# A change to a kernel

A Trainium2 kernel in Tile. Each change is traced through the code before it is run; then its result is given, and at the end why.

## The inputs

From the reference program:

~~~python
kernel_name = 'mk_adaln_d1_jaxref_r4_bb4f68'
~~~

The reference program's inputs, by name, type and shape:

~~~text
L0_attn_x: float32 [8, 2048, 256]
L0_attn_Wq: float32 [256, 1024]
L0_attn_Wk: float32 [256, 1024]
L0_attn_Wv: float32 [256, 1024]
L0_attn_Wo: float32 [1024, 256]
L0_attn_Wa: float32 [256, 16]
L0_attn_ba: float32 [16]
L0_ffn_gate_W: float32 [256, 8]
L0_ffn_gate_b: float32 [8]
L0_ffn_expert_W: float32 [8, 256, 256]
L0_ffn_expert_b: float32 [8, 256]
L0_c: float32 [8, 256]
L0_wmod: float32 [256, 1536]
~~~

## The kernel

This version passes the check below.

~~~python
from contextlib import ExitStack
import concourse.bass as bass
import concourse.tile as tile
from concourse import mybir
from concourse.masks import make_identity
from concourse._compat import with_exitstack
F32 = mybir.dt.float32
AF = mybir.ActivationFunctionType
ALU = mybir.AluOpType
AX = mybir.AxisListType
P = 128
C = 128
G = 2
GT = G * C
DH = 64
LN_EPS = 1e-5
ATTN_EPS = 1e-6
DECAY_SHIFT = 2.0
W_MIN = 0.1
SCORE_MIN = 1e-4
TOP_K = 2
@with_exitstack
def adaln_block_kernel(
    ctx: ExitStack,
    tc: tile.TileContext,
    x: bass.AP,
    wq: bass.AP,
    wk: bass.AP,
    wv: bass.AP,
    wo: bass.AP,
    wa: bass.AP,
    ba: bass.AP,
    gate_w: bass.AP,
    gate_b: bass.AP,
    expert_w: bass.AP,
    expert_b: bass.AP,
    c: bass.AP,
    wmod: bass.AP,
    out: bass.AP,
):
    nc = tc.nc
    B, N, D = x.shape
    F = wq.shape[1]
    H = F // DH
    NP = H // 2
    KD = D // P
    E = gate_w.shape[1]
    NG = N // GT
    cpool = ctx.enter_context(tc.tile_pool(name="cpool", bufs=1))
    psum = ctx.enter_context(tc.tile_pool(name="psum", bufs=2, space=bass.MemoryType.PSUM))
    dram = ctx.enter_context(tc.tile_pool(name="dram", bufs=3, space=bass.MemoryType.DRAM))
    def mm_tile(name):
        return psum.tile([P, 512], F32, tag="mm", name=name, bufs=3)
    def sm_tile(name):
        return psum.tile([P, 4, C], F32, tag="sm", name=name, bufs=2)
    def sc_tile(name):
        return psum.tile([P, 4, C], F32, tag="sc", name=name, bufs=3)
    nc.scalar.preload_act_table_set("natural_log_exp_and_others")
    ident = cpool.tile([P, P], F32, tag="ident", name="ident")
    make_identity(nc, ident)
    ones = cpool.tile([P, P], F32, tag="ones", name="ones")
    nc.gpsimd.memset(ones, 1.0)
    sel = cpool.tile([P, 2, 32], F32, tag="sel", name="sel")
    nc.gpsimd.memset(sel, 0.0)
    for u in range(2):
        for q in range(2):
            nc.gpsimd.memset(sel[q * DH : (q + 1) * DH, u, 2 * q + u : 2 * q + u + 1], 1.0)
    firsts = cpool.tile([P, G, E], F32, tag="firsts", name="firsts")
    for e in range(E):
        nc.vector.memset(firsts[:, :, e : e + 1], float(E - e))
    c_sb = cpool.tile([B, D], F32, tag="c_sb", name="c_sb")
    nc.sync.dma_start(out=c_sb, in_=c)
    wgate_sb = cpool.tile([P, KD, 2, D], F32, tag="wgate_sb", name="wgate_sb")
    wmod_v = wmod.rearrange("(k p) (n s d) -> p k n s d", p=P, n=2, d=D)
    for k in range(KD):
        nc.scalar.dma_start(out=wgate_sb[:, k], in_=wmod_v[:, k, :, 2, :])
    def weights(ap, cols, name, eng):
        t = cpool.tile([P, ap.shape[0] // P, cols], F32, tag=name, name=name)
        eng.dma_start(out=t, in_=ap.rearrange("(k p) f -> p k f", p=P))
        return t
    silu = cpool.tile([B, D], F32, tag="silu", name="silu")
    nc.vector.tensor_scalar(silu, c_sb, -80.0, None, ALU.max)
    nc.scalar.activation(silu, silu, AF.Exp, scale=-1.0)
    nc.vector.tensor_scalar(silu, silu, 1.0, None, ALU.add)
    nc.vector.reciprocal(silu, silu)
    nc.vector.tensor_mul(silu, silu, c_sb)
    pt = mm_tile("pt_silu")
    for k in range(KD):
        nc.tensor.transpose(pt[:, k * B : (k + 1) * B], silu[:, k * P : (k + 1) * P], ident[:B, :B])
    siluT = cpool.tile([P, KD, B], F32, tag="siluT", name="siluT")
    nc.vector.tensor_copy(siluT.rearrange("p k b -> p (k b)"), pt[:, : KD * B])
    modT = {}
    with tc.tile_pool(name="early", bufs=1) as early:
        wmod_sb = early.tile([P, KD, 4, D], F32, tag="wmod_sb", name="wmod_sb")
        for n in range(2):
            for k in range(KD):
                nc.scalar.dma_start(
                    out=wmod_sb[:, k, 2 * n : 2 * n + 2, :], in_=wmod_v[:, k, n, 0:2, :]
                )
        pm = mm_tile("pm_mod")
        for n, which in enumerate((0, 1, 3, 4)):
            t = cpool.tile([P, KD, B], F32, tag=f"modT{which}", name=f"modT{which}")
            modT[which] = t
            for half in range(KD):
                col = (n * KD + half) * B
                for k in range(KD):
                    nc.tensor.matmul(
                        pm[:, col : col + B],
                        wmod_sb[:, k, n, half * P : (half + 1) * P],
                        siluT[:, k, :],
                        start=(k == 0),
                        stop=(k == KD - 1),
                    )
            nc.vector.tensor_scalar(
                t.rearrange("p k b -> p (k b)"),
                pm[:, n * KD * B : (n + 1) * KD * B],
                float(n % 2),
                None,
                ALU.add,
            )
    wk2 = ctx.enter_context(tc.tile_pool(name="wk2", bufs=2))
    def load_x(b, g):
        xt = wk2.tile([P, G, D], F32, tag="xt", name=f"xt_{b}_{g}", bufs=4)
        nc.sync.dma_start(
            out=xt, in_=x[b, g * GT : (g + 1) * GT, :].rearrange("(c p) d -> p c d", p=P)
        )
        return xt
    wa_raw = weights(wa, H, "wa_raw", nc.scalar)
    wa_sb = cpool.tile([P, KD, 32], F32, tag="wa_sb", name="wa_sb")
    nc.gpsimd.memset(wa_sb, 0.0)
    bias_a = cpool.tile([G * 32, 1], F32, tag="bias_a", name="bias_a")
    nc.gpsimd.memset(bias_a, 0.0)
    for k in range(KD):
        nc.vector.tensor_copy(
            wa_sb[:, k, :H].rearrange("p (q j) -> p q j", q=2),
            wa_raw[:, k, :].rearrange("p (j q) -> p q j", q=2),
        )
    for r in range(2 * G):
        row = (r // 2) * 32 + (r % 2) * NP
        nc.sync.dma_start(
            out=bias_a[row : row + NP, :],
            in_=ba.rearrange("(j q o) -> q j o", q=2, o=1)[r % 2],
        )
    wq_sb = weights(wq, F, "wq_sb", nc.sync)
    wk_sb = weights(wk, F, "wk_sb", nc.scalar)
    wv_sb = weights(wv, F, "wv_sb", nc.sync)
    wo_sb = weights(wo, D, "wo_sb", nc.scalar)
    gate_sb = weights(gate_w, E, "gate_sb", nc.scalar)
    gateb_sb = cpool.tile([P, E], F32, tag="gateb_sb", name="gateb_sb")
    nc.sync.dma_start(out=gateb_sb, in_=gate_b.partition_broadcast(P))
    ew_sb = cpool.tile([P, KD, E, D], F32, tag="ew_sb", name="ew_sb")
    for k in range(KD):
        (nc.sync, nc.scalar)[k % 2].dma_start(
            out=ew_sb[:, k], in_=expert_w[:, k * P : (k + 1) * P, :].rearrange("e p f -> p e f")
        )
    eb_sb = cpool.tile([E, D], F32, tag="eb_sb", name="eb_sb")
    nc.sync.dma_start(out=eb_sb, in_=expert_b)
    nc.vector.tensor_scalar(bias_a, bias_a, DECAY_SHIFT, None, ALU.add)
    def gates(b):
        col = wk2.tile([P, KD, P], F32, tag="gcol", name=f"gcol_{b}", bufs=1)
        nc.gpsimd.tensor_copy(col, siluT[:, :, b : b + 1].to_broadcast([P, KD, P]))
        pg = mm_tile(f"pg_{b}")
        for n in range(2):
            for k in range(KD):
                nc.tensor.matmul(
                    pg[:, n * D : (n + 1) * D],
                    col[:, k, :],
                    wgate_sb[:, k, n, :],
                    start=(k == 0),
                    stop=(k == KD - 1),
                )
        sign = wk2.tile([P, 2 * D], F32, tag="low", name=f"gsign_{b}")
        nc.vector.tensor_scalar(sign, pg, 0.0, 2.0, ALU.is_ge, ALU.mult)
        ab = wk2.tile([P, 2 * D], F32, tag="low", name=f"gabs_{b}")
        nc.scalar.activation(ab, pg, AF.Abs)
        nc.vector.tensor_scalar(ab, ab, 0.25, None, ALU.max)
        gt = wk2.tile([P, 2 * D], F32, tag="gt", name=f"gt_{b}", bufs=2)
        nc.vector.scalar_tensor_tensor(gt, sign, 1.0, ab, ALU.subtract, ALU.mult)
        nc.vector.tensor_scalar(gt[:, D:], gt[:, D:], 1.0 / TOP_K, None, ALU.mult)
        return gt.rearrange("p (n d) -> p n d", n=2)
    def norm_stats(sides, tag):
        k = len(sides)
        mv = wk2.tile([P, 2 * G, 2], F32, tag="mv", name=f"mv_{tag}")
        for i, xt in enumerate(sides):
            for ch in range(G):
                st = wk2.tile([P, 6], F32, tag="st", name=f"st_{tag}_{i}_{ch}", bufs=4)
                nc.vector.bn_stats(st, xt[:, ch, :])
                nc.vector.bn_aggr(mv[:, i * G + ch, :], st)
        v = wk2.tile([P, 2 * G], F32, tag="lnv", name=f"lnv_{tag}")
        y = wk2.tile([P, 2 * G], F32, tag="lny", name=f"lny_{tag}")
        n = k * G
        nc.vector.tensor_scalar(v[:, :n], mv[:, :n, 1], LN_EPS, None, ALU.add)
        nc.scalar.activation(y[:, :n], v[:, :n], AF.Ln)
        nc.scalar.activation(y[:, :n], y[:, :n], AF.Exp, scale=-0.5)
        return sides, mv, v, y, n
    def norm_rows(stats, tag):
        sides, mv, v, y, n = stats
        t = wk2.tile([P, 2 * G], F32, tag="lnt", name=f"lnt_{tag}")
        nc.vector.tensor_mul(t[:, :n], v[:, :n], y[:, :n])
        nc.vector.tensor_mul(t[:, :n], t[:, :n], y[:, :n])
        nc.vector.tensor_scalar(t[:, :n], t[:, :n], -0.5, 1.5, ALU.mult, ALU.add)
        nc.vector.tensor_mul(y[:, :n], y[:, :n], t[:, :n])
        rows = []
        for i, xt in enumerate(sides):
            rows.append([])
            for ch in range(G):
                r = wk2.tile([P, D], F32, tag="lnn", name=f"lnn_{tag}_{i}_{ch}", bufs=4)
                at = i * G + ch
                nc.vector.tensor_scalar(
                    r, xt[:, ch, :], mv[:, at, 0:1], y[:, at : at + 1], ALU.subtract, ALU.mult
                )
                rows[-1].append(r)
        return rows
    def modulated(rows, b, shift, scale, tag):
        pn = mm_tile(f"pn_{tag}")
        for ch in range(G):
            for half in range(KD):
                nc.tensor.transpose(
                    pn[:, half * GT + ch * C : half * GT + (ch + 1) * C],
                    rows[ch][:, half * P : (half + 1) * P],
                    ident,
                )
        hT = wk2.tile([P, KD, GT], F32, tag=f"hT{shift}", name=f"hT_{tag}")
        for half in range(KD):
            nc.scalar.activation(
                hT[:, half, :],
                pn[:, half * GT : (half + 1) * GT],
                AF.Identity,
                bias=modT[shift][:, half, b : b + 1],
                scale=modT[scale][:, half, b : b + 1],
            )
        return hT
    def project(hT, nm, tag):
        w = wq_sb if nm == "q" else wk_sb
        r = wk2.tile([P, NP, GT], F32, tag=f"{nm}T", name=f"{nm}T_{tag}")
        yield r
        for jj in range(0, NP, 2):
            pp = mm_tile(f"p{nm}_{tag}_{jj}")
            for j in range(2):
                for k in range(KD):
                    nc.tensor.matmul(
                        pp[:, j * GT : (j + 1) * GT],
                        w[:, k, (jj + j) * P : (jj + j + 1) * P],
                        hT[:, k, :],
                        start=(k == 0),
                        stop=(k == KD - 1),
                    )
            low = wk2.tile([P, 2 * GT], F32, tag="low", name=f"low{nm}_{tag}_{jj}", bufs=2)
            high = r[:, jj : jj + 2, :].rearrange("p j t -> p (j t)")
            nc.scalar.activation(low, pp, AF.Relu, scale=-1.0)
            nc.scalar.activation(low, low, AF.Exp, scale=-1.0)
            nc.vector.scalar_tensor_tensor(high, pp, 0.0, low, ALU.max, ALU.add)
            yield
    R2 = G * 32
    def decays(hT, tag):
        pa = mm_tile(f"pa_{tag}")
        for k in range(KD):
            for ch in range(G):
                nc.tensor.matmul(
                    pa[ch * 32 : (ch + 1) * 32, :C],
                    wa_sb[:, k, :],
                    hT[:, k, ch * C : (ch + 1) * C],
                    start=(k == 0),
                    stop=(k == KD - 1),
                )
        y = wk2.tile([R2, C], F32, tag="ay", name=f"ay_{tag}", bufs=1)
        nc.vector.tensor_scalar(y, pa[:R2, :C], bias_a, 0.0, ALU.add, ALU.min)
        e = wk2.tile([R2, C], F32, tag="ae", name=f"ae_{tag}", bufs=1)
        nc.scalar.activation(e, pa[:R2, :C], AF.Abs, bias=bias_a)
        nc.scalar.activation(e, e, AF.Exp, scale=-1.0)
        nc.scalar.activation(e, e, AF.Ln, bias=1.0)
        nc.vector.tensor_sub(e, e, y)
        le = wk2.tile([R2, 2, C], F32, tag="le", name=f"le_{tag}", bufs=2)
        nc.vector.tensor_tensor_scan(le[:, 0, :], ones[:R2, :C], e, 0.0, ALU.mult, ALU.add)
        nc.scalar.activation(le[:, 1, :], le[:, 0, :], AF.Exp, scale=-1.0)
        led = dram.tile([2, R2, C], F32, tag="led", name=f"led_{tag}")
        nc.sync.dma_start(out=led.rearrange("n r t -> r n t"), in_=le)
        left = wk2.tile([R2, C], F32, tag="left", name=f"left_{tag}", bufs=1)
        nc.vector.tensor_scalar(left, le[:, 0, :], le[:, 0, C - 1 : C], None, ALU.subtract)
        nc.scalar.activation(left, left, AF.Exp)
        a = wk2.tile([R2, C], F32, tag="aa", name=f"aa_{tag}", bufs=1)
        nc.scalar.activation(a, e, AF.Exp, scale=-1.0)
        ad = dram.tile([H, G, C], F32, tag="ad", name=f"ad_{tag}")
        for ch in range(G):
            nc.sync.dma_start(out=ad[:, ch, :], in_=a[ch * 32 : ch * 32 + H, :])
        return le, left, led, ad
    def by_token(le, left, tag):
        pc = mm_tile(f"pc_{tag}")
        nc.tensor.transpose(pc[:, :R2], le[:, 0, :], ident[:R2, :R2])
        nc.tensor.transpose(pc[:, R2 : 2 * R2], left, ident[:R2, :R2])
        lt = wk2.tile([P, 2, G, 32], F32, tag="lt", name=f"lt_{tag}")
        nc.vector.tensor_copy(lt.rearrange("p n c r -> p (n c r)"), pc[:, : 2 * R2])
        return lt
    def spread_pairs(dst, src):
        for q in range(2):
            nc.sync.dma_start(
                out=dst[q * DH : (q + 1) * DH],
                in_=src[q * NP : (q + 1) * NP].partition_broadcast(DH),
            )
    def chunk_decays(led, lt, ch, tag):
        dec = wk2.tile([P, H, C], F32, tag="dec", name=f"dec_{tag}", bufs=2)
        nc.sync.dma_start(out=dec, in_=led[0, ch * 32 : ch * 32 + H, :].partition_broadcast(P))
        el = wk2.tile([P, NP, C], F32, tag="el", name=f"el_{tag}", bufs=2)
        spread_pairs(el, led[1, ch * 32 : ch * 32 + H, :])
        yield dec, el
        nc.gpsimd.affine_select(
            out=dec, in_=dec, compare_op=ALU.is_ge, fill=1e30, base=0,
            pattern=[[0, H], [1, C]], channel_multiplier=-1,
        )
        for h in range(H):
            nc.scalar.activation(
                dec[:, h, :], dec[:, h, :], AF.Exp, scale=-1.0, bias=lt[:, 0, ch, h : h + 1]
            )
            if h % 4 == 3:
                yield
    def key_sums(kT, ad, z, tag):
        at = wk2.tile([P, NP, GT], F32, tag="at", name=f"at_{tag}", bufs=1)
        spread_pairs(at, ad.rearrange("h c t -> h (c t)"))
        zz = wk2.tile([P, NP, GT], F32, tag="zz", name=f"zz_{tag}", bufs=1)
        z_new = wk2.tile([P, NP], F32, tag="z", name=f"z_{tag}")
        yield zz, z_new
        for j in range(NP):
            nc.vector.tensor_tensor_scan(
                zz[:, j, :],
                at[:, j, :],
                kT[:, j, :],
                0.0 if z is None else z[:, j : j + 1],
                ALU.mult,
                ALU.add,
            )
            if j % 2:
                nc.vector.tensor_copy(z_new[:, j - 1 : j + 1], zz[:, j - 1 : j + 1, GT - 1])
                yield
    def denominators(qT, zz, tag):
        pd = mm_tile(f"pd_{tag}")
        for u in range(2):
            for g in range(4):
                nc.tensor.matmul(
                    pd[g * 32 : (g + 1) * 32, :GT],
                    sel[:, u, :],
                    zz[:, 2 * g + u, :],
                    start=(u == 0),
                    stop=(u == 1),
                )
        rd = wk2.tile([P, GT], F32, tag="rd", name=f"rd_{tag}", bufs=1)
        nc.vector.tensor_scalar(rd, pd[:, :GT], ATTN_EPS, None, ALU.add)
        nc.vector.reciprocal(rd, rd)
        rdd = dram.tile([P, GT], F32, tag="rdd", name=f"rdd_{tag}")
        nc.sync.dma_start(out=rdd, in_=rd)
        rbs = []
        for ch in range(G):
            rb = wk2.tile([P, NP, C], F32, tag="rb", name=f"rb_{tag}_{ch}", bufs=2)
            for q in range(2):
                for u in range(2):
                    nc.sync.dma_start(
                        out=rb.rearrange("p (g u) t -> p g u t", u=2)[
                            q * DH : (q + 1) * DH, :, u, :
                        ],
                        in_=rdd.rearrange("(g r) t -> r g t", g=4)[
                            2 * q + u, :, ch * C : (ch + 1) * C
                        ].partition_broadcast(DH),
                    )
            rbs.append(rb)
        return rbs
    class Chunk:
        def __init__(self, cur, ch, S, last, gt, tag):
            self.xt, self.hT, self.qT, self.kT, self.lt = (
                cur.xt, cur.hT, cur.qT, cur.kT, cur.lt
            )
            self.dec, self.el = cur.dec_el[ch]
            self.whole, self.rb = cur.whole[ch], cur.rb[ch]
            self.ch, self.S, self.last, self.gt, self.tag = ch, S, last, gt, tag
            self.tok = slice(ch * C, (ch + 1) * C)
            self.oT = wk2.tile([P, NP, C], F32, tag="oT", name=f"oT_{tag}", bufs=1)
        def scores(self, half):
            sc = [sc_tile(f"sc_{self.tag}_{half}_{q}") for q in range(2)]
            for i in range(4):
                for q in range(2):
                    rows = slice(q * DH, (q + 1) * DH)
                    nc.tensor.matmul(
                        sc[q][:, i, :],
                        self.kT[rows, half * 4 + i, self.tok],
                        self.qT[rows, half * 4 + i, self.tok],
                        start=True,
                        stop=True,
                    )
            for q in range(2):
                w4 = self.dec[:, q * NP + half * 4 : q * NP + half * 4 + 4, :]
                nc.vector.tensor_mul(w4, sc[q], w4)
        def keys(self):
            if self.last:
                return
            self.kd = wk2.tile([P, H, DH], F32, tag="kd", name=f"kd_{self.tag}", bufs=1)
            for i in range(2):
                pk = mm_tile(f"pk_{self.tag}_{i}")
                for j in range(4):
                    nc.tensor.transpose(
                        pk[:, j * P : (j + 1) * P], self.kT[:, i * 4 + j, self.tok], ident
                    )
                nc.vector.tensor_mul(
                    self.kd[:, i * 8 : (i + 1) * 8, :].rearrange("p (j q) d -> p j q d", q=2),
                    pk.rearrange("p (j q d) -> p j q d", q=2, d=DH),
                    self.lt[:, 1, self.ch, :H]
                    .rearrange("p (q j) -> p j q", q=2)[:, i * 4 : i * 4 + 4, :]
                    .unsqueeze(3)
                    .to_broadcast([P, 4, 2, DH]),
                )
        def values(self, i):
            if i == 0:
                self.v = wk2.tile([P, F], F32, tag="v", name=f"v_{self.tag}")
            pv = mm_tile(f"pv_{self.tag}_{i}")
            for k in range(KD):
                nc.tensor.matmul(
                    pv,
                    self.hT[:, k, self.tok],
                    wv_sb[:, k, i * 512 : (i + 1) * 512],
                    start=(k == 0),
                    stop=(k == KD - 1),
                )
            nc.scalar.copy(self.v[:, i * 512 : (i + 1) * 512], pv)
        def outputs(self, half):
            po = sm_tile(f"po_{self.tag}_{half}")
            if self.S is not None:
                for i in range(4):
                    for q in range(2):
                        rows = slice(q * DH, (q + 1) * DH)
                        nc.tensor.matmul(
                            po[rows, i, :],
                            self.S[rows, half * 4 + i, :],
                            self.el[rows, half * 4 + i, :],
                            start=(i == 0),
                            stop=False,
                            skip_group_check=True,
                        )
            for i in range(4):
                for q in range(2):
                    j = half * 4 + i
                    h = 2 * j + q
                    nc.tensor.matmul(
                        po[q * DH : (q + 1) * DH, i, :],
                        self.v[:, h * DH : (h + 1) * DH],
                        self.dec[:, q * NP + j, :],
                        start=(self.S is None and i == 0),
                        stop=True,
                        skip_group_check=True,
                    )
            nc.vector.tensor_mul(
                self.oT[:, half * 4 : half * 4 + 4, :],
                po,
                self.rb[:, half * 4 : half * 4 + 4, :],
            )
        def state(self):
            if self.last:
                return None
            S_new = wk2.tile([P, NP, DH], F32, tag="S", name=f"S_{self.tag}")
            if self.S is not None:
                nc.gpsimd.tensor_mul(
                    S_new, self.S, self.whole.unsqueeze(2).to_broadcast([P, NP, DH])
                )
            ps = sm_tile(f"ps_{self.tag}").rearrange("p i t -> p (i t)").rearrange(
                "p (j d) -> p j d", d=DH
            )
            for j in range(NP):
                for q in range(2):
                    h = 2 * j + q
                    nc.tensor.matmul(
                        ps[q * DH : (q + 1) * DH, j, :],
                        self.kd[:, h, :],
                        self.v[:, h * DH : (h + 1) * DH],
                        start=True,
                        stop=True,
                    )
            if self.S is None:
                nc.vector.tensor_copy(S_new, ps)
            else:
                nc.vector.tensor_add(S_new, ps, S_new)
            return S_new
        def project(self):
            pw = mm_tile(f"pw_{self.tag}")
            for j in range(NP):
                nc.tensor.matmul(
                    pw[:, :D], self.oT[:, j, :], wo_sb[:, j, :], start=(j == 0), stop=(j == NP - 1)
                )
            dx = wk2.tile([P, D], F32, tag="dx", name=f"dx_{self.tag}", bufs=1)
            nc.vector.tensor_mul(dx, pw[:, :D], self.gt[:, 0, :])
            nc.gpsimd.tensor_add(self.xt[:, self.ch, :], self.xt[:, self.ch, :], dx)
    def routing(h2T, tag):
        pg = mm_tile(f"pgate_{tag}")
        for ch in range(G):
            for k in range(KD):
                nc.tensor.matmul(
                    pg[:, ch * E : (ch + 1) * E],
                    h2T[:, k, ch * C : (ch + 1) * C],
                    gate_sb[:, k, :],
                    start=(k == 0),
                    stop=(k == KD - 1),
                )
        def small(nm, cols=E):
            return wk2.tile([P, G, cols], F32, tag=f"r{nm}", name=f"r{nm}_{tag}")
        def wide(ap):
            return ap.to_broadcast([P, G, E])
        p, col, mark, taken, picked = (
            small("p"), small("col", 1), small("mark"), small("taken"), small("picked"),
        )
        nc.vector.tensor_add(
            p,
            pg[:, : G * E].rearrange("p (c e) -> p c e", c=G),
            gateb_sb.unsqueeze(1).to_broadcast([P, G, E]),
        )
        nc.vector.tensor_scalar(p, p, SCORE_MIN, None, ALU.max)
        nc.vector.tensor_reduce(col, p, AX.X, ALU.max)
        nc.vector.tensor_sub(p, p, wide(col))
        nc.scalar.activation(p, p, AF.Exp)
        comb = small("comb")
        yield comb
        nc.vector.tensor_reduce(col, p, AX.X, ALU.add)
        nc.vector.reciprocal(col, col)
        nc.vector.tensor_mul(p, p, wide(col))
        for n in range(TOP_K):
            left = p if n == 0 else mark
            if n:
                nc.vector.scalar_tensor_tensor(mark, picked, -2.0, p, ALU.mult, ALU.add)
            nc.vector.tensor_reduce(col, left, AX.X, ALU.max)
            nc.vector.tensor_tensor(mark, left, wide(col), ALU.is_equal)
            nc.vector.tensor_mul(mark, mark, firsts)
            nc.vector.tensor_reduce(col, mark, AX.X, ALU.max)
            one = picked if n == 0 else taken
            nc.vector.tensor_tensor(one, mark, wide(col), ALU.is_equal)
            if n:
                nc.vector.tensor_add(picked, picked, taken)
            yield
        nc.vector.scalar_tensor_tensor(comb, p, W_MIN, picked, ALU.max, ALU.mult)
        nc.vector.tensor_reduce(col, comb, AX.X, ALU.add)
        nc.vector.reciprocal(col, col)
        nc.vector.tensor_mul(comb, comb, wide(col))
        yield
    def experts(xt, h2T, comb, gt, b, g, tag):
        acc = wk2.tile([P, G, D], F32, tag="acc", name=f"acc_{tag}")
        pt = mm_tile(f"pct_{tag}")
        for ch in range(G):
            nc.tensor.transpose(pt[:E, ch * C : (ch + 1) * C], comb[:, ch, :], ident)
        combT = wk2.tile([E, GT], F32, tag="combT", name=f"combT_{tag}")
        nc.vector.tensor_copy(combT, pt[:E, :GT])
        yield
        pb = mm_tile(f"pb_{tag}")
        for ch in range(G):
            nc.tensor.matmul(
                pb[:, ch * D : (ch + 1) * D],
                combT[:, ch * C : (ch + 1) * C],
                eb_sb,
                start=True,
                stop=True,
            )
        nc.scalar.copy(acc.rearrange("p c d -> p (c d)"), pb)
        yield
        for ch in range(G):
            for ee in range(0, E, 2):
                pz = mm_tile(f"pz_{tag}_{ch}_{ee}")
                for k in range(KD):
                    nc.tensor.matmul(
                        pz,
                        h2T[:, k, ch * C : (ch + 1) * C],
                        ew_sb[:, k, ee : ee + 2, :].rearrange("p e f -> p (e f)"),
                        start=(k == 0),
                        stop=(k == KD - 1),
                    )
                for e in range(2):
                    nc.vector.scalar_tensor_tensor(
                        acc[:, ch, :],
                        pz[:, e * D : (e + 1) * D],
                        comb[:, ch, ee + e : ee + e + 1],
                        acc[:, ch, :],
                        ALU.mult,
                        ALU.add,
                    )
                if ee + 2 == E:
                    nc.gpsimd.tensor_mul(acc[:, ch, :], acc[:, ch, :], gt[:, 1, :])
                    nc.gpsimd.tensor_add(xt[:, ch, :], xt[:, ch, :], acc[:, ch, :])
                if ee + 2 == E and ch == G - 1:
                    nc.sync.dma_start(
                        out=out[b, g * GT : (g + 1) * GT, :].rearrange("(c p) d -> p c d", p=P),
                        in_=xt,
                    )
                yield
    class Group:
        def __init__(self, n):
            self.b, self.g = divmod(n, NG)
            self.tag = f"{self.b}_{self.g}"
            self.xt = load_x(self.b, self.g)
            self.dec_el, self.whole, self.rb = [None] * G, [None] * G, [None] * G
            self.last = self.g == NG - 1
    def advance(gen, k=1):
        for _ in range(k):
            if gen is not None:
                next(gen, None)
    def decayed_queries(x, ch):
        if x.g == 0 and ch == 0:
            return
        el = x.dec_el[ch][1]
        x.whole[ch] = wk2.tile([P, NP], F32, tag="whole", name=f"whole_{x.tag}_{ch}", bufs=3)
        nc.gpsimd.tensor_copy(x.whole[ch], el[:, :, C - 1])
        nc.gpsimd.tensor_mul(el, el, x.qT[:, :, ch * C : (ch + 1) * C])
    total = B * NG
    live = {0: Group(0)}
    live[0].gt = gates(0)
    rows = norm_rows(norm_stats([live[0].xt], "first"), "first")
    S = z = None
    with tc.manual_schedule():
        for n in range(-1, total + 1):
            here, ahead, prev = live.get(n), live.get(n + 1), live.pop(n - 1, None)
            if n + 2 < total:
                live[n + 2] = Group(n + 2)
            kp = qp = dk = zk = ex = rt = None
            c0 = c1 = None
            if here:
                if here.g == 0:
                    S = None
                c0 = Chunk(here, 0, S, False, here.gt, f"{here.tag}_0")
                c0.scores(0)
                c0.keys()
            if ahead:
                ahead.hT = modulated(rows[0], ahead.b, 0, 1, f"a{ahead.tag}")
            if here:
                c0.scores(1)
            if prev:
                prev.h2T = modulated(rows[-1], prev.b, 3, 4, f"f{prev.tag}")
            if here:
                c0.values(0)
                c0.values(1)
            if ahead:
                le, left, led, ad = decays(ahead.hT, ahead.tag)
            if prev:
                rt = routing(prev.h2T, prev.tag)
                comb = next(rt)
            if ahead:
                kp = project(ahead.hT, "k", ahead.tag)
                ahead.kT = next(kp)
                zk = key_sums(ahead.kT, ad, None if ahead.g == 0 else z, ahead.tag)
                zz, z = next(zk)
            advance(kp)
            if here:
                c0.outputs(0)
            advance(rt)
            if here:
                c0.outputs(1)
                S = c0.state()
            advance(rt)
            advance(kp)
            if ahead:
                ahead.lt = by_token(le, left, ahead.tag)
                dk = chunk_decays(led, ahead.lt, 0, f"{ahead.tag}_0")
                ahead.dec_el[0] = next(dk)
            advance(rt)
            if here:
                c0.project()
            advance(kp, 2)
            if prev:
                ex = experts(prev.xt, prev.h2T, comb, prev.gt, prev.b, prev.g, prev.tag)
            if here:
                c1 = Chunk(here, 1, S, here.last, here.gt, f"{here.tag}_1")
                c1.scores(0)
                c1.keys()
            advance(ex)
            advance(dk)
            if here:
                c1.scores(1)
            advance(ex)
            if here:
                c1.values(0)
            advance(zk)
            if here:
                c1.values(1)
            advance(dk)
            advance(zk)
            if ahead:
                qp = project(ahead.hT, "q", ahead.tag)
                ahead.qT = next(qp)
            for jj in range(4):
                advance(qp)
                advance(dk, jj % 2)
                if jj >= 2:
                    advance(zk)
                if ahead:
                    nc.gpsimd.tensor_mul(
                        zz[:, 2 * jj : 2 * jj + 2, :],
                        zz[:, 2 * jj : 2 * jj + 2, :],
                        ahead.qT[:, 2 * jj : 2 * jj + 2, :],
                    )
                if here and jj == 1:
                    c1.outputs(0)
                    c1.outputs(1)
                    S = c1.state()
            if ahead:
                decayed_queries(ahead, 0)
                dk = chunk_decays(led, ahead.lt, 1, f"{ahead.tag}_1")
                ahead.dec_el[1] = next(dk)
            if here:
                c1.project()
            advance(ex, 2)
            if n + 2 < total and n + 2 > 0:
                far = live[n + 2]
                far.gt = gates(far.b) if far.g == 0 else live[n + 1].gt
            after = [live[n + 2].xt] if n + 2 < total else []
            if here:
                after.append(here.xt)
            if after:
                stats = norm_stats(after, f"s{n}")
            advance(ex, 2)
            if ahead:
                ahead.rb = denominators(ahead.qT, zz, ahead.tag)
                advance(dk)
            for part in range(4):
                if after and part == 2:
                    rows = norm_rows(stats, f"{n}")
                advance(ex)
                advance(dk)
            if ahead:
                decayed_queries(ahead, 1)
_INS = [
    "L0_attn_x", "L0_attn_Wq", "L0_attn_Wk", "L0_attn_Wv", "L0_attn_Wo", "L0_attn_Wa",
    "L0_attn_ba", "L0_ffn_gate_W", "L0_ffn_gate_b", "L0_ffn_expert_W", "L0_ffn_expert_b",
    "L0_c", "L0_wmod",
]
_OUTS = [((8, 2048, 256), "float32")]
def kernel(**inputs):
    import numpy as _np
    import concourse.bacc as _bacc
    import concourse.tile as _tile
    from concourse import mybir as _mybir
    from concourse.bass_utils import run_bass_kernel_spmd as _run
    nc = _bacc.Bacc("TRN2", target_bir_lowering=False, num_devices=1)
    arrays, args = {}, []
    for name in _INS:
        a = _np.ascontiguousarray(inputs[name])
        arrays[f"in_{name}_dram"] = a
        args.append(
            nc.dram_tensor(
                f"in_{name}_dram", a.shape, _mybir.dt.from_np(a.dtype), kind="ExternalInput"
            ).ap()
        )
    for i, (shape, dtype) in enumerate(_OUTS):
        dt = _mybir.dt.from_np(_np.dtype(dtype))
        args.append(nc.dram_tensor(f"out_{i}_dram", shape, dt, kind="ExternalOutput").ap())
    with _tile.TileContext(nc) as tc:
        adaln_block_kernel(tc, *args)
    r = _run(nc, [arrays], core_ids=[0])
    return r.results[0]["out_0_dram"]
~~~

## The check

Each version is built for the chip and then run in the instruction-level simulator with its race detector on. The run must end, and the outputs must be finite and agree with the reference within bounds. A version can fail by a data race, a semaphore race, a deadlock, NaN or inf, wrong values, a read of memory that it has not written, or a refusal by the build. The simulator fills memory that was never written with NaN and refuses most reads of bytes that still belong to an earlier tile. Tile gives a tile its slot at its first write; tiles of one tag take their slots in the order in which the code first writes them, while other ready work may be reordered; a deadlock over slots is found when the kernel is built.

## Change 1, to the kernel above

~~~diff
--- before.py
+++ after.py
@@ -144,7 +144,17 @@
     wq_sb = weights(wq, F, "wq_sb", nc.sync)
     wk_sb = weights(wk, F, "wk_sb", nc.scalar)
     wv_sb = weights(wv, F, "wv_sb", nc.sync)
-    wo_sb = weights(wo, D, "wo_sb", nc.scalar)
+    wo_sb = cpool.tile([P, NP, D], F32, tag="wo_sb", name="wo_sb")
+    wo_v = wo.rearrange("(g u q p) f -> u q p g f", u=2, q=2, p=DH)
+    for u in range(2):
+        for q in range(2):
+            half = q ^ u
+            nc.scalar.dma_start(
+                out=wo_sb[half * DH : (half + 1) * DH].rearrange("p (g u) f -> p g u f", u=2)[
+                    :, :, u, :
+                ],
+                in_=wo_v[u, q],
+            )
     gate_sb = weights(gate_w, E, "gate_sb", nc.scalar)
     gateb_sb = cpool.tile([P, E], F32, tag="gateb_sb", name="gateb_sb")
     nc.sync.dma_start(out=gateb_sb, in_=gate_b.partition_broadcast(P))
@@ -352,9 +362,10 @@
             rb = wk2.tile([P, NP, C], F32, tag="rb", name=f"rb_{tag}_{ch}", bufs=2)
             for q in range(2):
                 for u in range(2):
+                    half = q ^ u
                     nc.sync.dma_start(
                         out=rb.rearrange("p (g u) t -> p g u t", u=2)[
-                            q * DH : (q + 1) * DH, :, u, :
+                            half * DH : (half + 1) * DH, :, u, :
                         ],
                         in_=rdd.rearrange("(g r) t -> r g t", g=4)[
                             2 * q + u, :, ch * C : (ch + 1) * C
@@ -424,8 +435,9 @@
                 for i in range(4):
                     for q in range(2):
                         rows = slice(q * DH, (q + 1) * DH)
+                        to = q ^ (i & 1)
                         nc.tensor.matmul(
-                            po[rows, i, :],
+                            po[to * DH : (to + 1) * DH, i, :],
                             self.S[rows, half * 4 + i, :],
                             self.el[rows, half * 4 + i, :],
                             start=(i == 0),
@@ -433,11 +445,12 @@
                             skip_group_check=True,
                         )
             for i in range(4):
-                for q in range(2):
+                for to in range(2):
                     j = half * 4 + i
+                    q = to ^ (i & 1)
                     h = 2 * j + q
                     nc.tensor.matmul(
-                        po[q * DH : (q + 1) * DH, i, :],
+                        po[to * DH : (to + 1) * DH, i, :],
                         self.v[:, h * DH : (h + 1) * DH],
                         self.dec[:, q * NP + j, :],
                         start=(self.S is None and i == 0),
~~~

### Trace

1. Hunks in order.
 - `wo_sb`: same tag and shape `[P, NP, D]`, filled by four scalar-queue DMAs instead of one. The destination half is `q ^ u`.
 - `denominators`: the four DMAs into `rb` write partition half `q ^ u` instead of `q`.
 - `outputs`, state loop: the destination half in PSUM tile `po` (tag `sm`, one 2 KiB bank) is `to = q ^ (i & 1)`. The operands stay on `rows` of `q`.
 - `outputs`, value loop: it runs over `to`, with `q = to ^ (i & 1)`.
 - No pool tag, `bufs` count or explicit semaphore changes.

2. `wo_sb` bytes. F = 16 heads × 64 = 1024, since `NP` = 8 is fixed by the four `jj` trips. In `"(g u q p) f -> u q p g f"` with u=2, q=2, p=64, g is 4. Row index = g·256 + u·128 + q·64 + p, so j = 2g+u and head h = 2j+q.
 - Source `wo_v[u, q]` is [64, 4, 256]. The destination, half `q ^ u` rearranged to p g u f and indexed at u, is [64, 4, 256] too.
 - Trips (u,q): (0,0)→half 0, (0,1)→half 1, (1,0)→half 1, (1,1)→half 0. For each u both halves are written once, so all 128 × 8 × 256 elements exist before `project` reads them.
 - Dim 0 of the destination steps single partitions, and the innermost run is a contiguous 1 KiB. Nothing is left unwritten, and the footprint is what it was.

3. `rb` bytes. `rdd` row 32g + 2q + u holds the denominator of pair j = 2g+u, side q, because `sel[q half, u, 2q+u]` is 1 and `zz[:, 2*g+u, :]` is the moving operand. The DMA takes `2 * q + u` and writes it to half `q ^ u`, pair slot u. Four trips cover (half, u) = (0,0), (0,1) through q=1, (1,0), (1,1) through q=0. All of `rb` is written, with head (j, q) at half q ^ (j & 1).

4. Does `po` use the same mapping? j = `half * 4 + i`, so j & 1 = i & 1.
 - State loop: side q goes to `q ^ (i & 1)`.
 - Value loop: i=1, to=0 gives q=1, h = 2j+1, and `dec[:, NP + j, :]`, which is side 1. i=2, to=0 gives q=0. i=3, to=1 gives q=0.
 - Both loops agree with `rb` and `wo_sb`. `oT` is read only by the full-partition contraction `self.oT[:, j, :], wo_sb[:, j, :]`, where a common partition permutation cancels. The arithmetic is right if every write lands.

5. Could the start flags clear live partial sums now that halves are swapped? With S present, i=0 q=0 starts half 0 (quadrants 0-1) and i=0 q=1 starts half 1 (quadrants 2-3). Those two run before any other write to the bank. Later columns find clear bits and overwrite, then the value loop adds onto set bits. With S None, i=0, to=0 and to=1 do the same. The Trainium skill on PSUM gives the cleared region as bank × quadrants written, and odd i has no start. No partial sum is lost through the bits.

6. Operand legality of the crossed tiles: for i=1, q=0, lhsT is `self.S[0:64, ...]`, [64, 64], and rhs is `self.el[0:64, ...]`, [64, 128], with output `po[64:128, 1, :]`. The row position is 0 and the column position 64, both multiples of 32. The TensorE page composes row and column tiles freely, so the crossed position is a legal operand choice.

7. Do the crossed tiles now share memory across row tiles? State loop issue order, as (row tile → output half):
 - i=0: rows 0 → half 0; rows 64 → half 1.
 - i=1: rows 0 → half 1; rows 64 → half 0.
 - i=2: rows 0 → half 0; rows 64 → half 1.
 - i=3: rows 0 → half 1; rows 64 → half 0.
 Before the change row tile 0 wrote only quadrants 0-1 and row tile 64 only quadrants 2-3, so the two never met in a bank × quadrant. Now (i=0, q=1) and the very next (i=1, q=0) both write quadrants 2-3 of the same `po` bank, from rows 64-127 and rows 0-63.

8. Is there a wait between those two? Both are TensorE instructions on one PSUM tile, so Tile leaves them to queue order. Program-order start is not exclusion here: the TensorE material in the Trainium skill has matmuls on different row tiles running concurrently, starting about 4 ns apart, while 128 columns stream for about 53 ns. Disjoint columns (i=0 against i=1) do not help. The Trainium skill on PSUM states that two TensorE writes from different row tiles of one tiling mode into one bank × quadrant raise `PSUM_COLLISION`, with four or more fp32 columns per matmul. Each of these has 128 columns. Tile's bank tracking does not serialize this case; it asks for a separate PSUM tile per row tile.

9. Is there a printed line that separates them? `po` is one `sm_tile` of `[P, 4, C]` F32 = 4·128·4 = 2048 bytes, exactly one bank, so i=0 and i=1 cannot be in different banks. No vector or scalar instruction sits between the trips. `scores` shows the contrasting form: its two row tiles write `sc[0]` and `sc[1]`, separate tiles in separate banks.

10. When is it reached? At n=0, chunk 0 has S None, so `outputs` skips the state loop; the value loop has K=128 and uses all rows. Then `S = c0.state()` gives chunk 1 an S, and `c1.outputs(0)` at jj == 1 runs the state loop. It recurs in every later chunk except the first of each batch.

11. Other places. `outputs` still ends in one vector read of all of `po`, ordered by Tile. The three added scalar-queue DMAs only lengthen the setup. No slot order changes, so no new deadlock over slots is visible.

12. Weighing: layout, coverage and start flags all hold, so wrong values, unwritten reads and a refusal have little support. The certain new feature is back-to-back writes from row tiles 0 and 64 into the same bank and quadrants with nothing ordering them, first in `c1.outputs(0)` of the first group. The expected failure is a PSUM bank conflict between matmuls. The remaining doubt is whether the check models concurrency of row tiles inside TensorE.

Verdict before the run: it fails with a data race (chance of passing: 23 in 100).

### Result

The version failed with a data race.

~~~text
PsumBankConflict: PSUM bank conflict (core 0): PE WRITE(po_0_0_1_0_717) and the earlier PE WRITE(po_0_0_1_0_717) both use PSUM bank 7, partitions 64-95, and nothing orders them: the earlier instruction is PE instruction #204 and engine PE is only synchronized with PE instructions through #192. PSUM collision: two Tensor Engine matmuls from different row tiles (stationary operands at SBUF partitions 64 and 0, tiling mode 64x64) write the same PSUM bank quadrant (partitions 64-127 and 64-127) without ordering. The PE array runs different row tiles of one tiling mode concurrently; on trn2 this is NRT error 1004 (PSUM_COLLISION) at 4 or more fp32 columns per matmul and silently wrong sums at 1-2 columns.
Prior Instruction I-719 :  PE Matmult wait:S[DMAHW4_49]>=80 out=[dt.float32@po_0_0_1_0_717_set+32768:[[512, 64], [1, 128]]] in=[dt.float32@el_0_0_1_373_set+65536:[[1024, 64], [1, 128]], dt.float32@S_0_0_0_560_set+32768:[[512, 64], [1, 64]]] start_tensor_calc=True stop_tensor_calc=False tile_size=(64, 64) tile_position=(64, 64) 
Current Instruction I-720 :  PE Matmult out=[dt.float32@po_0_0_1_0_717_set+32896:[[512, 64], [1, 128]]] in=[dt.float32@el_0_0_1_373_set+128:[[1024, 64], [1, 128]], dt.float32@S_0_0_0_560_set+64:[[512, 64], [1, 64]]] start_tensor_calc=False stop_tensor_calc=False tile_size=(64, 64) tile_position=(0, 64) 
~~~

## Trying a fix

Steps 7 to 10 found it: PE WRITE I-719 has `tile_position=(64, 64)`, I-720 has `tile_position=(0, 64)`, and both write partitions 64-127 of bank 7 in `po_0_0_1_0_717`. Each row tile needs its own PSUM tile, with start flags and reads to match.

~~~diff
--- before.py
+++ after.py
@@ -431,5 +431,5 @@
             nc.scalar.copy(self.v[:, i * 512 : (i + 1) * 512], pv)
         def outputs(self, half):
-            po = sm_tile(f"po_{self.tag}_{half}")
+            po = [sm_tile(f"po_{self.tag}_{half}_{q}") for q in range(2)]
             if self.S is not None:
                 for i in range(4):
@@ -438,8 +438,8 @@
                         to = q ^ (i & 1)
                         nc.tensor.matmul(
-                            po[to * DH : (to + 1) * DH, i, :],
+                            po[q][to * DH : (to + 1) * DH, i, :],
                             self.S[rows, half * 4 + i, :],
                             self.el[rows, half * 4 + i, :],
-                            start=(i == 0),
+                            start=(i < 2),
                             stop=False,
                             skip_group_check=True,
@@ -451,16 +451,21 @@
                     h = 2 * j + q
                     nc.tensor.matmul(
-                        po[to * DH : (to + 1) * DH, i, :],
+                        po[q][to * DH : (to + 1) * DH, i, :],
                         self.v[:, h * DH : (h + 1) * DH],
                         self.dec[:, q * NP + j, :],
-                        start=(self.S is None and i == 0),
+                        start=(self.S is None and i < 2),
                         stop=True,
                         skip_group_check=True,
                     )
-            nc.vector.tensor_mul(
-                self.oT[:, half * 4 : half * 4 + 4, :],
-                po,
-                self.rb[:, half * 4 : half * 4 + 4, :],
-            )
+            pairs = slice(half * 2, half * 2 + 2)
+            for q in range(2):
+                for u in range(2):
+                    to = q ^ u
+                    rows = slice(to * DH, (to + 1) * DH)
+                    nc.vector.tensor_mul(
+                        self.oT.rearrange("p (g u) t -> p g u t", u=2)[rows, pairs, u, :],
+                        po[q].rearrange("p (g u) t -> p g u t", u=2)[rows, :, u, :],
+                        self.rb.rearrange("p (g u) t -> p g u t", u=2)[rows, pairs, u, :],
+                    )
         def state(self):
             if self.last:
~~~

Row tile 0 now writes only `po[0]` and row tile 64 only `po[1]`, in two banks. Trips i=0 and i=1 each start a different half, so no partial sum loses its bits. The four products read only written bytes. PSUM stays at eight banks; the two `sm` slots are both taken by one call, and the next call waits for its products, which come earlier in the code. Slot waits are the main risk, and a small one. Chance of passing: 88 in 100.

The patched version passed the check.

The pass confirms that separate banks for the two 64-row tiles, with starts at `i < 2` and four half-products, cure the fault and keep the crossed halves; the patched version was not run on a chip. No run tested a hunk alone. A PSUM tile for each row tile is one cure and not, as the text before the patch puts it, a need: by the rule, one tile for even `i` and one for odd `i` would also keep the two row tiles in different quadrants of each bank. Given up: one `outputs` call takes both `sm` slots, so the next call's matmuls wait for its products instead of overlapping them. The code shows no other place to mend.

## Why change 1 failed

On the Trainium skill's PSUM page, two TensorE writes from different row tiles of one tiling mode may not meet in one bank × quadrant without ordering, and queue order gives none. Before the change side q wrote only half q, so the row tiles used different quadrants. A chip would be harmed too: at 128 columns the skill gives error 1004.

The trace in hindsight. The forecast was right. Steps 7 to 9 decided it and hold. Step 10 also placed the first occurrence correctly. The result settles the doubt of step 12: the check does model row tiles running concurrently. Steps 2 and 3 on the swapped layout of `wo_sb` and `rb` fit the patched version, which leaves those lines unchanged and passed. The starts that step 5 found sound for one shared bank had to be set anew once the writes were split over two.

To carry over. When a change redirects the output half of 64-row matmuls, list row tile against bank × quadrant for every write into each PSUM tile: two row tiles of one tiling mode must not meet there unordered, even at disjoint columns, because TensorE queue order does not separate them.
